# A change to a kernel

A Trainium2 kernel in Tile for eight cores. Each change is traced through the code before it is run; then its result is given, and at the end why.

## The inputs

From the reference program:

~~~python
kernel_name = 'mk_prb_d1_jaxref_r2_f980ef'
~~~

The reference program's inputs, by name, type and shape, before any split over the cores:

~~~text
L0_attn_x: bfloat16 [4, 2048, 512]
L0_attn_W_in: bfloat16 [2048, 512]
L0_attn_conv_w: bfloat16 [1024, 1, 4]
L0_attn_conv_b: bfloat16 [1024]
L0_attn_W_B: bfloat16 [64, 1024]
L0_attn_W_C: bfloat16 [1024, 64]
L0_attn_D_param: bfloat16 [1024]
L0_attn_W_out: bfloat16 [512, 1024]
L0_attn_ln_gamma: bfloat16 [512]
L0_attn_ln_beta: bfloat16 [512]
L0_ffn_gate_w: bfloat16 [8, 512]
L0_ffn_ln_gamma: bfloat16 [512]
L0_ffn_ln_beta: bfloat16 [512]
L0_ffn_fc1s: bfloat16 [8, 2048, 512]
L0_ffn_b1s: bfloat16 [8, 2048]
L0_ffn_fc2s: bfloat16 [8, 512, 2048]
L0_ffn_b2s: bfloat16 [8, 512]
~~~

## The kernel

This version passes the check below.

~~~python
import numpy as np
import ml_dtypes
import concourse.bass as bass
import concourse.tile as tile
from concourse.libnrt import PhysicalAddress, get_dma_mask_from_physical, logical_to_physical_core_id
from concourse import mybir
F32 = mybir.dt.float32
BF16 = mybir.dt.bfloat16
I32 = mybir.dt.int32
U32 = mybir.dt.uint32
ALU = mybir.AluOpType
ACTF = mybir.ActivationFunctionType
AXES = ("core_a", "core_b", "hbm")
GROUP = [list(range(8))]
def input_shard_spec():
    return {
        "L0_ffn_fc1s": (AXES, None, None),
        "L0_ffn_b1s": (AXES, None),
        "L0_ffn_fc2s": (AXES, None, None),
        "L0_ffn_b2s": (AXES, None),
    }
def kernel(tc, ins, outs):
    nc = tc.nc
    x = ins["L0_attn_x"]
    xf = x[:, :, :].flatten_outer_dims()
    out = outs[0][:, :, :].flatten_outer_dims()
    W_in, W_out = ins["L0_attn_W_in"], ins["L0_attn_W_out"]
    W_B, W_C = ins["L0_attn_W_B"], ins["L0_attn_W_C"]
    pid = nc.partition_id()
    P = 128
    pp = np.arange(P)
    tab = {}
    cols = []
    def add(name, a):
        tab[name] = (sum(c.shape[1] for c in cols), a.shape[1])
        cols.append(a.astype(np.float32))
    add("ones", np.ones((P, P)))
    add("tri", (pp[:, None] < pp[None, :]) * 1.0)
    add("ident", np.eye(P))
    add("G", ((pp[:, None] // 8) == np.arange(16)[None, :]) * 1.0)
    NPASS = 7
    add("kstep", np.stack([(pp // 8 + 1) * 16.0 ** -(i + 1) for i in range(NPASS)], 1))
    add("p64", pp[:, None] * 64)
    add("ip1", pp[:, None] + 1 + 128 * np.arange(8)[None, :])
    add("ccol", np.tile(np.arange(64)[None, :], (P, 1)))
    add("mhalf", np.full((P, 8), -0.5))
    cst_np = np.concatenate(cols, 1)
    cst_d = nc.inline_tensor(cst_np, name="cst_tab")
    iota_d = nc.inline_tensor(np.arange(1024, dtype=np.float32)[None, :], name="iota_tab")
    idb_d = nc.inline_tensor(np.eye(P).astype(ml_dtypes.bfloat16), name="idb_tab")
    dec_d = nc.inline_tensor(
        np.tile((0.95 ** np.arange(1, 1025, dtype=np.float64))[None, :], (64, 1)).astype(np.float32), name="dec_tab")
    odd_d = nc.inline_tensor(
        np.tile((np.arange(8) % 2)[:, None], (1, P)).astype(np.float32), name="odd_tab")
    v_all = nc.dram_tensor("v_all", [8192], F32)
    h_all = nc.dram_tensor("h_all", [8, 64], F32)
    CW = (128,) * 4
    CO = (0, 128, 256, 384)
    dense = [nc.dram_tensor(f"dense{i}", [8192, w], BF16) for i, w in enumerate(CW)]
    from contextlib import ExitStack
    with ExitStack() as ctx:
        cp = ctx.enter_context(tc.sbuf_pool(name="const", bufs=1))
        wp = ctx.enter_context(tc.sbuf_pool(name="work", bufs=2))
        ps_t = ctx.enter_context(tc.psum_pool(name="ps_t", bufs=2))
        ps_m = ctx.enter_context(tc.psum_pool(name="ps_m", bufs=4))
        ps_s = ctx.enter_context(tc.psum_pool(name="ps_s", bufs=2))
        warm = cp.tile([1, 2], F32, name="warm")
        nc.vector.memset(warm[:], 0.0)
        nc.scalar.activation(out=warm[:], in_=warm[:], func=ACTF.Silu)
        xo = cp.tile([P, 8, 512], BF16, name="xo")
        xsrc = xf[bass.ds(pid * 1024, 1024), :].rearrange("(p j) d -> p j d", p=P)
        idb = cp.tile([P, P], BF16, name="idb")
        nc.sync.dma_start(out=idb[:], in_=idb_d[:, :])
        wwk = cp.tile([P, 2048], BF16, name="wwk", tag="m4")
        win = wwk[:, 0:1024].rearrange("p (t d) -> p t d", t=2)
        nc.sync.dma_start(out=win, in_=W_in[bass.ds(pid * 256, 256), :].rearrange("(t p) d -> p t d", p=P))
        gw = cp.tile([8, 512], BF16, name="gw")
        nc.sync.dma_start(out=gw[:], in_=ins["L0_ffn_gate_w"][:, :])
        for h in range(2):
            nc.sync.dma_start(out=xo[:, h * 4:h * 4 + 4, :], in_=xsrc[:, h * 4:h * 4 + 4, :])
        cst = cp.tile([P, cst_np.shape[1]], F32, name="cst")
        nc.sync.dma_start(out=cst[:], in_=cst_d[:, :])
        def C(name):
            a, n = tab[name]
            return cst[:, a:a + n]
        halo = cp.tile([3, 512], BF16, name="halo")
        nc.sync.dma_start(out=halo[:], in_=xf[bass.ds((pid // 2) * 2048 + 1021, 3), :])
        odd = cp.tile([P, 1], F32, name="odd")
        nc.sync.dma_start(out=odd[:], in_=odd_d[bass.ds(pid, 1), :].rearrange("a p -> p a"))
        wO = cp.tile([P, 4, P], BF16, name="wO")
        nc.sync.dma_start(out=wO[:], in_=W_out[:, bass.ds(pid * 128, 128)].rearrange("(t p) c -> p t c", p=P))
        prm = cp.tile([40, P], BF16, name="prm")
        nc.sync.dma_start(out=prm[0:8, :], in_=ins["L0_attn_conv_b"][:].rearrange("(a p) -> a p", p=P))
        nc.sync.dma_start(out=prm[8:16, :], in_=ins["L0_attn_D_param"][:].rearrange("(a p) -> a p", p=P))
        nc.sync.dma_start(out=prm[16:32, :], in_=ins["L0_ffn_b1s"][:, :].rearrange("o (a p) -> (o a) p", p=P))
        nc.sync.dma_start(out=prm[32:36, :], in_=ins["L0_ffn_ln_gamma"][:].rearrange("(a p) -> a p", p=P))
        nc.sync.dma_start(out=prm[36:40, :], in_=ins["L0_ffn_ln_beta"][:].rearrange("(a p) -> a p", p=P))
        cwr = cp.tile([8, P, 4], BF16, name="cwr")
        nc.sync.dma_start(out=cwr[:], in_=ins["L0_attn_conv_w"][:, :, :].rearrange("(a p) o k -> a p (o k)", p=P))
        b2r = cp.tile([P, 512], BF16, name="b2r")
        nc.gpsimd.memset(b2r[:], 0.0)
        nc.sync.dma_start(out=b2r[0:1, :], in_=ins["L0_ffn_b2s"][:, :])
        bcw = cp.tile([P, 4096], BF16, name="bcw", tag="cl3")
        wB = bcw[0:64, 0:1024]
        nc.sync.dma_start(out=wB, in_=W_B[:, :])
        wC = bcw[:, 1024:1536].rearrange("p (t s) -> p t s", s=64)
        nc.sync.dma_start(out=wC, in_=W_C[:, :].rearrange("(t p) s -> p t s", p=P))
        lgb = cp.tile([P, 2, 512], BF16, name="lgb")
        nc.sync.dma_start(out=lgb[:, 0, :], in_=ins["L0_attn_ln_gamma"][:].partition_broadcast(P))
        nc.sync.dma_start(out=lgb[:, 1, :], in_=ins["L0_attn_ln_beta"][:].partition_broadcast(P))
        zero = cp.tile([P, 512], BF16, name="zero")
        nc.gpsimd.memset(zero[:], 0.0)
        onesb = cp.tile([P, P], BF16, name="onesb")
        nc.gpsimd.memset(onesb[:], 0.0)
        nc.gpsimd.memset(onesb[0:1, :], 1.0)
        nc.gpsimd.memset(bcw[64:128, 2048:4096], 0.0)
        eps = cp.tile([P, 1], F32, name="eps")
        nc.gpsimd.memset(eps[:], 1e-5)
        c95 = cp.tile([64, 1], F32, name="c95")
        nc.gpsimd.memset(c95[:], 0.95)
        iota = cp.tile([P, 1024], F32, name="iota")
        nc.sync.dma_start(out=iota[:], in_=iota_d[0, :].partition_broadcast(P))
        winb = wwk[:, 1024:2048].rearrange("p (k e) -> p k e", k=4)
        pt = ps_t.tile([P, 4, 2, P], BF16, tag="pt", name="pt")
        for dt in range(4):
            for t in range(2):
                nc.tensor.transpose(pt[:, dt, t, :], win[:, t, dt * 128:(dt + 1) * 128], idb[:])
        nc.scalar.copy(out=winb, in_=pt[:].rearrange("p k t q -> p k (t q)"))
        wot = cp.tile([P, 512], BF16, name="wot")
        pt = ps_t.tile([P, 4, P], BF16, tag="pt", name="pt")
        for t in range(4):
            nc.tensor.transpose(pt[:, t, :], wO[:, t, :], idb[:])
        nc.scalar.copy(out=wot[:], in_=pt[:].rearrange("p t q -> p (t q)"))
        winT = cp.tile([P, 8, 4, 256], BF16, name="winT", tag="big0")
        with tc.collective(replica_groups=GROUP, shared_outs=[winT[:]], sems=1, stream="w") as cc:
            (recv,) = cc.sems
            inc = cc.remote_dma_broadcast_einops(winT[:], winb, remote_sem=recv, repeat="R p k e -> S p R k e")
            wsend = cc.last_trigger
            cc.wait_inc(recv, inc, acquire=[winT[:]])
        def rstd_of(var_ap, shape, tag):
            r = wp.tile(shape, F32, tag=tag, name=tag)
            nc.vector.tensor_scalar(out=r[:], in0=var_ap, scalar1=1e-5, scalar2=None, op0=ALU.add)
            nc.gpsimd.tensor_tensor(out=r[:], in0=r[:], in1=cst[0:shape[0], tab["mhalf"][0]:tab["mhalf"][0] + shape[1]], op=ALU.pow)
            return r
        with tc.high_priority():
            st = cp.tile([P, 8, 6], F32, name="st")
            mv = cp.tile([P, 8, 2], F32, name="mv")
            for j in range(8):
                nc.vector.bn_stats(out=st[:, j, :], in_=xo[:, j, :])
            for j in range(8):
                nc.vector.bn_aggr(out=mv[:, j, :], in_=st[:, j, :])
            with tc.issue_after(wsend.ins):
                rstd = rstd_of(mv[:, :, 1], [P, 8], "rstd")
            sth = cp.tile([3, 6], F32, name="sth")
            mvh = cp.tile([3, 2], F32, name="mvh")
            nc.vector.bn_stats(out=sth[:], in_=halo[:])
            nc.vector.bn_aggr(out=mvh[:], in_=sth[:])
            with tc.issue_after(wsend.ins):
                rh = rstd_of(mvh[:, 1:2], [3, 1], "rh")
            gT = cp.tile([P, 4, 9], BF16, name="gT")
            nc.vector.memset(gT[:, :, 8:9], 1.0)
            pt = ps_t.tile([P, 4, 8], BF16, tag="pt", name="pt")
            for dt in range(4):
                nc.tensor.transpose(pt[:, dt, :], gw[:, dt * 128:(dt + 1) * 128], idb[0:8, 0:8])
            nc.scalar.copy(out=gT[:, :, 0:8], in_=pt[:])
            gsum = cp.tile([P, 8], F32, name="gsum")
            pg = ps_s.tile([P, 8], F32, tag="ps", name="pg")
            onesbb = cp.tile([P, P], BF16, name="onesbb")
            nc.vector.memset(onesbb[:], 1.0)
            for dt in range(4):
                nc.tensor.matmul(pg[:], lhsT=onesbb[:], rhs=gT[:, dt, 0:8], start=dt == 0, stop=dt == 3)
            nc.scalar.copy(out=gsum[:], in_=pg[:])
            xT = cp.tile([P, 4, 1024], BF16, name="xT", tag="x0")
            for dt in range(4):
                pt = ps_t.tile([P, 8, P], BF16, tag="pt", name="pt")
                for j in range(8):
                    nc.tensor.transpose(pt[:, j, :], xo[:, j, dt * 128:(dt + 1) * 128], idb[:])
                eng = nc.scalar.copy
                eng(out=xT[:, dt, :], in_=pt[:].rearrange("p j q -> p (j q)"))
            psc = ps_s.tile([P, 8, 8], F32, tag="ps", name="psc")
            for j in range(8):
                for dt in range(4):
                    nc.tensor.matmul(psc[:, j, :], lhsT=xT[:, dt, j * 128:(j + 1) * 128], rhs=gT[:, dt, 0:8],
                                     start=dt == 0, stop=dt == 3)
            sc = cp.tile([P, 8, 8], F32, name="sc")
            tmp = cp.tile([P, 8, 8], F32, name="tmp")
            nc.vector.tensor_tensor(out=tmp[:], in0=mv[:, :, 0:1].to_broadcast([P, 8, 8]),
                                    in1=gsum[:].unsqueeze(1).to_broadcast([P, 8, 8]), op=ALU.mult)
            nc.vector.tensor_tensor(out=sc[:], in0=psc[:], in1=tmp[:], op=ALU.subtract)
            nc.vector.tensor_tensor(out=sc[:], in0=sc[:], in1=rstd[:].unsqueeze(2).to_broadcast([P, 8, 8]), op=ALU.mult)
            nc.scalar.activation(out=sc[:], in_=sc[:], func=ACTF.Tanh)
            nc.vector.tensor_scalar(out=sc[:], in0=sc[:], scalar1=1.0, scalar2=0.5, op0=ALU.add, op1=ALU.mult)
            vT = cp.tile([8, 1024], F32, name="vT", tag="t4a")
            for h in range(2):
                pv = ps_s.tile([8, 4, P], F32, tag="ps", name="pv")
                for j in range(4):
                    lpv = nc.tensor.transpose(pv[:, j, :], sc[:, h * 4 + j, :], C("ident"))
                nc.vector.tensor_copy(out=vT[:].rearrange("e (q j) -> e j q", j=8)[:, h * 4:(h + 1) * 4, :], in_=pv[:])
            with tc.collective(replica_groups=GROUP, shared_outs=[v_all[:]], sems=1, stream="v") as cc:
                (recv,) = cc.sems
                inc = cc.remote_dma_broadcast_einops(v_all[:], vT[:], remote_sem=recv, rearrange="R S t -> S (R t)")
                vsend = cc.last_trigger
                cc.wait_inc(recv, inc, acquire=[v_all[:]])
        T = cp.tile([P, 129], F32, name="T")
        vA = T[:, 64:128]
        vB = cp.tile([P, 1024], F32, name="vB", tag="t4b")
        with tc.high_priority():
            nc.vector.tensor_copy(out=T[:, 128:129], in_=C("p64"))
            vld = nc.sync.dma_start(out=vB[:], in_=v_all[:].rearrange("(q t) -> q t", q=8).unsqueeze(0).to_broadcast([16, 8, 1024]))
            vld = nc.sync.dma_start(out=vA, in_=v_all[:].rearrange("(p c) -> p c", p=P))
        f2 = cp.tile([P, 4, 2048], BF16, name="f2", tag="nat0")
        def clear(i):
            dmas = []
            w = CW[i]
            for q in range(4):
                dmas.append(nc.sync.dma_start(
                    out=dense[i][q * 2048:(q + 1) * 2048, :].rearrange("(p r) c -> p (r c)", p=P).rearrange("p (a b) -> p a b", b=512),
                    in_=zero[:].unsqueeze(1).to_broadcast([P, w // 32, 512])))
            return dmas
        f1 = cp.tile([P, 16, 512], BF16, name="f1", tag="nat1")
        with tc.issue_after(vld.ins):
            nc.sync.dma_start(out=f1[:], in_=ins["L0_ffn_fc1s"][0].rearrange("(t p) d -> p t d", p=P))
            nc.sync.dma_start(out=f2[:], in_=ins["L0_ffn_fc2s"][0].rearrange("(t p) f -> p t f", p=P))
            lz = (clear(0) + clear(1))[-1]
        xn = cp.tile([P, 8, 512], BF16, name="xn", tag="xn")
        base = xo
        for j in range(8):
            nc.vector.tensor_scalar(out=xn[:, j, :], in0=xo[:, j, :], scalar1=mv[:, j, 0:1], scalar2=rstd[:, j:j + 1],
                                    op0=ALU.subtract, op1=ALU.mult)
        with tc.issue_after(vsend.ins):
            for j in range(8):
                nc.gpsimd.tensor_tensor(out=base[:, j, :], in0=xn[:, j, :], in1=xo[:, j, :], op=ALU.add)
                nc.gpsimd.tensor_tensor(out=base[:, j, :], in0=base[:, j, :], in1=lgb[:, 1, :], op=ALU.add)
        nc.vector.tensor_scalar(out=rh[:], in0=rh[:], scalar1=odd[0:3, :], scalar2=None, op0=ALU.mult)
        xh = cp.tile([3, 512], BF16, name="xh")
        nc.vector.tensor_scalar(out=xh[:], in0=halo[:], scalar1=mvh[:, 0:1], scalar2=rh[:], op0=ALU.subtract, op1=ALU.mult)
        xnT = cp.tile([P, 4, 1024], BF16, name="xnT", tag="x1")
        xhT = cp.tile([P, 4, 3], BF16, name="xhT")
        with tc.issue_after(lpv.ins):
            for dt in range(4):
                pt = ps_t.tile([P, 8, P], BF16, tag="pt", name="pt")
                for j in range(8):
                    nc.tensor.transpose(pt[:, j, :], xn[:, j, dt * 128:(dt + 1) * 128], idb[:])
                (nc.vector.tensor_copy if dt % 2 else nc.scalar.copy)(out=xnT[:, dt, :].rearrange("p (q j) -> p j q", j=8), in_=pt[:])
            pt = ps_t.tile([P, 4, 4], BF16, tag="pt", name="pt")
            for dt in range(4):
                nc.tensor.transpose(pt[:, dt, 0:3], xh[:, dt * 128:(dt + 1) * 128], idb[0:3, 0:3])
            nc.scalar.copy(out=xhT[:], in_=pt[:, :, 0:3])
        pp_ = cp.tile([P, 40], F32, name="pp")
        pt = ps_t.tile([P, 40], BF16, tag="pt", name="pt")
        nc.tensor.transpose(pt[:], prm[:], idb[0:40, 0:40])
        nc.scalar.copy(out=pp_[:], in_=pt[:])
        cb, Dp, b1, ga, be = pp_[:, 0:8], pp_[:, 8:16], pp_[:, 16:32], pp_[:, 32:36], pp_[:, 36:40]
        cw = cp.tile([P, 4, 8], F32, name="cw")
        pt = ps_t.tile([P, 4, 8], BF16, tag="pt", name="pt")
        for k in range(4):
            nc.tensor.transpose(pt[:, k, :], cwr[:, :, k], idb[0:8, 0:8])
        nc.scalar.copy(out=cw[:], in_=pt[:])
        def transpose_rows(dst, src, t0, n_inner, nt, engs):
            for k in range(n_inner):
                pt = ps_t.tile([P, nt, P], BF16, tag="pt", name="pt")
                for t in range(nt):
                    nc.tensor.transpose(pt[:, t, :], src[:, t0 + t, k * 128:(k + 1) * 128], idb[:])
                eng = engs[k % len(engs)]
                eng(out=dst[:, k, t0 * 128:(t0 + nt) * 128], in_=pt[:].rearrange("p t q -> p (t q)"))
        ACP, VCP = nc.scalar.copy, nc.vector.tensor_copy
        def win_t(row, dt):
            return winT[:, row // 256, dt, row % 256:row % 256 + 128]
        sg = cp.tile([P, 8, 1024], BF16, name="sg", tag="sg")
        xi = cp.tile([P, 8, 1028], BF16, name="xi", tag="xi")
        def project(row, c):
            pm = ps_m.tile([P, 512], F32, tag="pm", name="pm")
            for dt in range(4):
                pmm[0] = nc.tensor.matmul(pm[:], lhsT=win_t(row, dt), rhs=xnT[:, dt, c * 512:(c + 1) * 512], start=dt == 0, stop=dt == 3)
            return pm
        def unit(n):
            et, c = n % 16 // 2, n % 2
            pm = project((0 if n < 16 else 1024) + et * 128, c)
            if n < 16:
                nc.scalar.copy(out=xi[:, et, 4 + c * 512:4 + (c + 1) * 512], in_=pm[:])
            else:
                nc.scalar.activation(out=sg[:, et, c * 512:(c + 1) * 512], in_=pm[:], func=ACTF.Silu)
        last = [lpv]
        todo = iter(range(32))
        def units(k):
            with tc.issue_after(last[0].ins):
                for n in [n for _, n in zip(range(k), todo)]:
                    unit(n)
            last[0] = pmm[0]
        pmm = [None]
        ph = ps_s.tile([P, 8, 4], F32, tag="ps", name="ph")
        for et in range(8):
            for dt in range(4):
                nc.tensor.matmul(ph[:, et, 0:3], lhsT=win_t(et * 128, dt), rhs=xhT[:, dt, :], start=dt == 0, stop=dt == 3)
        nc.scalar.copy(out=xi[:, :, 1:4], in_=ph[:, :, 0:3])
        units(4)
        with tc.high_priority():
            lo = cp.tile([P, 1], F32, name="lo")
            nc.vector.memset(lo[:], 0.0)
            for i in range(NPASS):
                thr = wp.tile([P, 1], F32, name="thr")
                nc.vector.tensor_tensor(out=thr[:], in0=lo[:], in1=C("kstep")[:, i:i + 1], op=ALU.add)
                junk = wp.tile([P, 1024], BF16, name="junk", tag="t2", bufs=4)
                cnt = wp.tile([P, 1], F32, name="cnt")
                nc.vector.tensor_scalar(out=junk[:], in0=vB[:], scalar1=thr[:], scalar2=None, op0=ALU.is_ge, op1=ALU.add,
                                        accum_out=cnt[:])
                gc = wp.tile([P, 16], F32, name="gc")
                nc.vector.tensor_scalar(out=gc[:], in0=C("G"), scalar1=cnt[:], scalar2=None, op0=ALU.mult)
                pc = ps_s.tile([P, 16], F32, tag="ps", name="pc")
                with tc.issue_after(last[0].ins):
                    last[0] = nc.tensor.matmul(pc[:], lhsT=C("ones"), rhs=gc[:], start=True, stop=True)
                units(2)
                jk = wp.tile([P, 16], F32, name="jk")
                jj = wp.tile([P, 1], F32, name="jj")
                nc.vector.tensor_scalar(out=jk[:], in0=pc[:], scalar1=1023.5, scalar2=None, op0=ALU.is_ge, op1=ALU.add,
                                        accum_out=jj[:])
                nc.vector.scalar_tensor_tensor(out=lo[:], in0=jj[:], scalar=float(16.0 ** -(i + 1)), in1=lo[:],
                                               op0=ALU.mult, op1=ALU.add)
            gt = cp.tile([P, 64], F32, name="gt")
            eq = cp.tile([P, 64], F32, name="eq")
            c2 = cp.tile([P, 2], F32, name="c2")
            nc.vector.tensor_scalar(out=gt[:], in0=vA, scalar1=lo[:], scalar2=None, op0=ALU.is_gt, op1=ALU.add,
                                    accum_out=c2[:, 0:1])
            nc.vector.tensor_scalar(out=eq[:], in0=vA, scalar1=lo[:], scalar2=None, op0=ALU.is_equal, op1=ALU.add,
                                    accum_out=c2[:, 1:2])
            po = ps_s.tile([P, 1], F32, tag="ps", name="po")
            with tc.issue_after(last[0].ins):
                nc.tensor.matmul(po[:], lhsT=C("ones"), rhs=c2[:, 0:1], start=True, stop=False)
                last[0] = nc.tensor.matmul(po[:], lhsT=C("tri"), rhs=c2[:, 1:2], start=False, stop=True)
            units(1)
            one64 = C("ones")[:, 0:64]
            eqs = cp.tile([P, 64], F32, name="eqs")
            nc.vector.tensor_tensor_scan(out=eqs[:], data0=one64, data1=eq[:], initial=0.0, op0=ALU.mult, op1=ALU.add)
            room = cp.tile([P, 1], F32, name="room")
            nc.vector.tensor_scalar(out=room[:], in0=po[:], scalar1=-1.0, scalar2=1024.5, op0=ALU.mult, op1=ALU.add)
            nc.vector.scalar_tensor_tensor(out=eq[:], in0=eqs[:], scalar=room[:], in1=eq[:], op0=ALU.is_le, op1=ALU.mult)
            sel = gt
            nc.vector.tensor_tensor(out=sel[:], in0=gt[:], in1=eq[:], op=ALU.add)
            rank = eqs
            nc.vector.tensor_tensor_scan(out=rank[:], data0=one64, data1=sel[:], initial=0.0, op0=ALU.mult, op1=ALU.add)
            po = ps_s.tile([P, 1], F32, tag="ps", name="po")
            with tc.issue_after(last[0].ins):
                last[0] = nc.tensor.matmul(po[:], lhsT=C("tri"), rhs=rank[:, 63:64], start=True, stop=True)
            units(2)
            off = cp.tile([P, 2], F32, name="off")
            nc.vector.tensor_copy(out=off[:, 0:1], in_=po[:])
            nc.vector.tensor_tensor(out=off[:, 1:2], in0=off[:, 0:1], in1=rank[:, 63:64], op=ALU.add)
            nc.vector.scalar_tensor_tensor(out=T[:, 0:64], in0=rank[:], scalar=off[:, 0:1], in1=sel[:], op0=ALU.add, op1=ALU.mult)
            M = cp.tile([P, 1024], F32, name="M", tag="m4")
            for h in range(2):
                s = slice(h * 512, h * 512 + 512)
                nc.vector.tensor_scalar(out=M[:, s], in0=iota[:, s], scalar1=off[:, 0:1], scalar2=None, op0=ALU.is_ge)
                nc.vector.scalar_tensor_tensor(out=M[:, s], in0=iota[:, s], scalar=off[:, 1:2], in1=M[:, s], op0=ALU.is_lt, op1=ALU.mult)
            idx = cp.tile([P, 8], I32, name="idx")
            kw = cp.tile([P, 8], F32, name="kw")
            cc_ = cp.tile([P, 8], F32, name="cc_")
            jk2 = cp.tile([P, 64], F32, name="jk2")
            xg = cp.tile([P, 8, 512], BF16, name="xg", tag="x0")
            idxu = idx[:].bitcast(U32)
            Rv = cp.tile([P, 8, 128], F32, name="Rv", tag="t4a")
            for a0 in (0, 2, 4, 6):
                pm = ps_s.tile([P, 2, 129], F32, tag="ps", name="pmx")
                with tc.issue_after(last[0].ins):
                  for a in (0, 1):
                    last[0] = nc.tensor.matmul(pm[:, a, :], lhsT=M[:, (a0 + a) * 128:(a0 + a + 1) * 128], rhs=T[:], start=True, stop=True)
                for a in (0, 1):
                    nc.vector.scalar_tensor_tensor(out=jk2[:], in0=pm[:, a, 0:64], scalar=C("ip1")[:, a0 + a:a0 + a + 1], in1=C("ccol"),
                                                   op0=ALU.is_equal, op1=ALU.mult, accum_out=cc_[:, a0 + a:a0 + a + 1])
                lidx = nc.vector.tensor_tensor(out=idx[:, a0:a0 + 2], in0=cc_[:, a0:a0 + 2], in1=pm[:, :, 128], op=ALU.add)
                for a in (a0, a0 + 1):
                    gat = nc.gpsimd.indirect_dma_start(out=xg[:, a, :], out_offset=None, in_=xf,
                                                       in_offset=bass.IndirectOffsetOnAxis(ap=idxu[:, a:a + 1], axis=0),
                                                       oob_is_err=False)
                nc.scalar.copy(out=Rv[:, a0:a0 + 2, :], in_=pm[:, :, 0:128])
        f1T = cp.tile([P, 4, 2048], BF16, name="f1T", tag="big1")
        for g in range(8):
            units(2)
            with tc.issue_after(last[0].ins):
                pt = ps_t.tile([P, 8, P], BF16, tag="pt", name="pt")
                for t in range(8):
                    last[0] = nc.tensor.transpose(pt[:, t, :], f1[:, g // 4 * 8 + t, g % 4 * 128:(g % 4 + 1) * 128], idb[:])
                nc.scalar.copy(out=f1T[:, g % 4, g // 4 * 1024:(g // 4 + 1) * 1024], in_=pt[:].rearrange("p t q -> p (t q)"))
        with tc.issue_after(lz.ins):
            for d in clear(2) + clear(3):
                tc.add_manual_dep(d.ins, gat.ins.name, mybir.DependencyInfo(mybir.DependencyClass.Sync, mybir.DependencyReason.DATA),
                                  reason="the gathers first")
        u = xi[:, :, 4:1028]
        with tc.issue_after(lidx.ins):
            for et in range(8):
                for c in (1, 0):
                    acc = wp.tile([P, 512], F32, name="acc", tag="t2", bufs=4)
                    o = 1 + c * 512
                    nc.vector.tensor_scalar(out=acc[:], in0=xi[:, et, o:o + 512], scalar1=cw[:, 0, et:et + 1], scalar2=cb[:, et:et + 1],
                                            op0=ALU.mult, op1=ALU.add)
                    for k in range(1, 4):
                        nc.vector.scalar_tensor_tensor(out=acc[:], in0=xi[:, et, o + k:o + k + 512], scalar=cw[:, k, et:et + 1],
                                                       in1=acc[:], op0=ALU.mult, op1=ALU.add)
                    th = wp.tile([P, 512], BF16, name="th")
                    nc.scalar.activation(out=th[:], in_=acc[:], func=ACTF.Tanh, scale=0.5)
                    nc.vector.tensor_scalar(out=th[:], in0=th[:], scalar1=1.0, scalar2=None, op0=ALU.add)
                    lcv = nc.gpsimd.tensor_tensor(out=u[:, et, c * 512:(c + 1) * 512], in0=th[:], in1=acc[:], op=ALU.mult)
        Dh = cp.tile([P, 8], F32, name="Dh")
        nc.vector.tensor_scalar(out=Dh[:], in0=Dp, scalar1=0.5, scalar2=None, op0=ALU.mult)
        yg = xg
        yT = cp.tile([P, 4, 1024], BF16, name="yT", tag="x1")
        sg2 = cp.tile([P, 8, 6], F32, name="sg2")
        mv2 = cp.tile([P, 8, 2], F32, name="mv2")
        r2 = cp.tile([P, 8], F32, name="r2")
        with tc.high_priority():
            for h in range(2):
                hs_ = slice(h * 4, h * 4 + 4)
                with tc.issue_after(lidx.ins):
                    for a in range(h * 4, h * 4 + 4):
                        nc.vector.bn_stats(out=sg2[:, a, :], in_=xg[:, a, :])
                        nc.vector.bn_aggr(out=mv2[:, a, :], in_=sg2[:, a, :])
                nc.vector.tensor_scalar(out=r2[:, hs_], in0=mv2[:, hs_, 1], scalar1=1.0 + 1e-5, scalar2=1e-10, op0=ALU.mult, op1=ALU.add)
                nc.gpsimd.tensor_tensor(out=r2[:, hs_], in0=r2[:, hs_], in1=C("mhalf")[:, hs_], op=ALU.pow)
                for a in range(h * 4, h * 4 + 4):
                    nc.vector.tensor_scalar(out=yg[:, a, :], in0=xg[:, a, :], scalar1=mv2[:, a, 0:1], scalar2=r2[:, a:a + 1],
                                            op0=ALU.subtract, op1=ALU.mult)
        def expert_in(h):
            with tc.high_priority(), tc.issue_after(last[0].ins):
                for dt in range(4):
                    pt = ps_t.tile([P, 4, P], BF16, tag="pt", name="pt")
                    for a in range(4):
                        nc.tensor.transpose(pt[:, a, :], yg[:, h * 4 + a, dt * 128:(dt + 1) * 128], idb[:])
                    o, i_ = yT[:, dt, h * 512:(h + 1) * 512], pt[:].rearrange("p a q -> p (a q)")
                    if dt % 2:
                        nc.vector.tensor_scalar(out=o, in0=i_, scalar1=ga[:, dt:dt + 1], scalar2=be[:, dt:dt + 1], op0=ALU.mult, op1=ALU.add)
                    else:
                        nc.scalar.activation(out=o, in_=i_, func=ACTF.Identity, scale=ga[:, dt:dt + 1], bias=be[:, dt:dt + 1])
        for a in range(8):
            nc.vector.scalar_tensor_tensor(out=jk2[:], in0=Rv[:, a, 0:64], scalar=C("ip1")[:, a:a + 1], in1=Rv[:, a, 64:128],
                                           op0=ALU.is_equal, op1=ALU.mult, accum_out=kw[:, a:a + 1])
        f2T = cp.tile([P, 16, 512], BF16, name="f2T", tag="f2T")
        hTs = [cp.tile([P, 8, 1024], BF16, name="hTa", tag="big0")]
        def expert1(ft, c):
            pm = ps_m.tile([P, 512], F32, tag="pm", name="pm")
            for dt in range(4):
                mm = nc.tensor.matmul(pm[:], lhsT=f1T[:, dt, ft * 128:(ft + 1) * 128], rhs=yT[:, dt, c * 512:(c + 1) * 512],
                                      start=dt == 0, stop=dt == 3)
            nc.scalar.activation(out=hTs[ft // 8][:, ft % 8, c * 512:(c + 1) * 512], in_=pm[:], func=ACTF.Gelu_apprx_tanh,
                                 bias=b1[:, ft:ft + 1])
            return mm
        def fc2_t(g):
            pt = ps_t.tile([P, 2, 512], BF16, tag="pt", name="pt")
            for h in range(2):
                for t in range(4):
                    ft = g * 2 + h
                    nc.tensor.transpose(pt[:, h, t * 128:(t + 1) * 128], f2[:, t, ft * 128:(ft + 1) * 128], idb[:])
            ACP(out=f2T[:, g * 2:g * 2 + 2, :], in_=pt[:])
        expert_in(0)
        for c in range(2):
            for ft in range(8):
                last[0] = expert1(ft, c)
                if ft % 2:
                    fc2_t(c * 4 + ft // 2)
                if (ft, c) == (4, 0):
                    expert_in(1)
        hTs.append(cp.tile([P, 8, 1024], BF16, name="hTb", tag="nat0"))
        for ft in range(8, 16):
            for c in range(2):
                expert1(ft, c)
        with tc.high_priority():
            wBT = bcw[:, 1536:2048].rearrange("p (t s) -> p t s", s=64)
            pt = ps_t.tile([P, 8, 64], BF16, tag="pt", name="pt")
            for t in range(8):
                nc.tensor.transpose(pt[:, t, :], wB[:, t * 128:(t + 1) * 128], idb[0:64, 0:64])
            VCP(out=wBT, in_=pt[:])
            wCT = bcw[0:64, 2048:3072]
            pt = ps_t.tile([64, 8, P], BF16, tag="pt", name="pt")
            for t in range(8):
                nc.tensor.transpose(pt[:, t, :], wC[:, t, :], idb[:])
            VCP(out=wCT, in_=pt[:].rearrange("s t q -> s (t q)"))
            bu = cp.tile([64, 1024], F32, name="bu", tag="t4a")
            for c in range(2):
                pm = ps_m.tile([64, 512], F32, tag="pm", name="pm")
                for et in range(8):
                    nc.tensor.matmul(pm[:], lhsT=wBT[:, et, :], rhs=u[:, et, c * 512:(c + 1) * 512], start=et == 0, stop=et == 7)
                nc.vector.tensor_scalar(out=bu[:, c * 512:(c + 1) * 512], in0=pm[:], scalar1=0.025, scalar2=None, op0=ALU.mult)
            hs = bu
            nc.vector.tensor_tensor_scan(out=hs[:], data0=c95[:].to_broadcast([64, 1024]), data1=bu[:], initial=0.0,
                                         op0=ALU.mult, op1=ALU.add)
            phe = ps_s.tile([1, 64], F32, tag="ps", name="phe")
            nc.tensor.matmul(phe[:], lhsT=hs[:, 1023:1024], rhs=cst[0:64, tab["ident"][0]:tab["ident"][0] + 64], start=True, stop=True)
            hrow = cp.tile([1, 64], F32, name="hrow")
            nc.vector.tensor_copy(out=hrow[:], in_=phe[:])
            with tc.collective(replica_groups=GROUP, shared_outs=[h_all[:, :]], sems=1, stream="h") as cc:
                (recv,) = cc.sems
                inc = cc.remote_dma_broadcast_einops(h_all[:, :], hrow[:], remote_sem=recv, repeat="R o s -> S (R o) s")
                hsend = cc.last_trigger
                cc.wait_inc(recv, inc, acquire=[h_all[:, :]])
            dec = cp.tile([64, 1024], F32, name="dec", tag="t4b")
            nc.sync.dma_start(out=dec[:], in_=dec_d[:, :])
            car = cp.tile([64, 1], F32, name="car")
            nc.sync.dma_start(out=car[:], in_=h_all[bass.ds((pid // 2) * 2, 1), :].rearrange("a s -> s a"))
            nc.vector.tensor_scalar(out=car[:], in0=car[:], scalar1=odd[0:64, :], scalar2=None, op0=ALU.mult)
            hsb = bcw[0:64, 3072:4096]
            nc.vector.scalar_tensor_tensor(out=hsb, in0=dec[:], scalar=car[:], in1=hs[:], op0=ALU.mult, op1=ALU.add)
        woT = cp.tile([P, 8, 512], BF16, name="woT", tag="x1")
        with tc.issue_after(hsend.ins):
            with tc.collective(replica_groups=GROUP, shared_outs=[woT[:]], sems=1, stream="wo") as cc:
                (recv,) = cc.sems
                inc = cc.remote_dma_broadcast_einops(woT[:], wot[:], remote_sem=recv, repeat="R p d -> S p R d")
                cc.wait_inc(recv, inc, acquire=[woT[:]])
        arv = {}
        ocp = []
        scat = {}
        def expert2(h, a):
            w, o = CW[h], CO[h]
            pm = ps_m.tile([P, w], F32, tag="pm", name="pm")
            for ft in range(16):
                nc.tensor.matmul(pm[:], lhsT=hTs[ft // 8][:, ft % 8, a * 128:(a + 1) * 128], rhs=f2T[:, ft, o:o + w],
                                 start=ft == 0, stop=False)
            nc.tensor.matmul(pm[:], lhsT=onesb[:], rhs=b2r[:, o:o + w], start=False, stop=True)
            oo = wp.tile([P, 128], BF16, name="oo", bufs=8)
            ocp.append(nc.scalar.activation(out=oo[:, 0:w], in_=pm[:], func=ACTF.Copy, scale=kw[:, a:a + 1]))
            sct = nc.gpsimd.indirect_dma_start(out=dense[h][:, :], out_offset=bass.IndirectOffsetOnAxis(ap=idxu[:, a:a + 1], axis=0),
                                               in_=oo[:, 0:w], in_offset=None, oob_is_err=False)
            for one in scat.setdefault(h, []):
                tc.declare_no_dep(sct.ins, one.ins, reason="a list names a token once, so its rows do not overlap")
            scat[h].append(sct)
        def exchange(h):
            w = CW[h]
            for g, tag in enumerate((("big1",), ("nat1",), ("sg",), ("big1",))[h]):
                n = 8
                t = cp.tile([P, 8, n, w], BF16, name=f"arv{h}{g}", tag=tag)
                arv[h, g] = t
                with tc.collective(replica_groups=GROUP, shared_outs=[t[:]], sems=1, stream=f"a{h}{g}") as cc:
                    (recv,) = cc.sems
                    inc = cc.remote_dma_broadcast_einops(
                        t[:], dense[h][:, :].rearrange("(s p j) c -> s p j c", p=P, j=8)[:, :, g * n:(g + 1) * n, :],
                        remote_sem=recv, rearrange="R S p j c -> S p R j c")
                    cc.wait_inc(recv, inc, acquire=[t[:]])
        yy = u
        ylast = []
        def state_out(et):
            for c in range(2):
                pm = ps_m.tile([P, 512], F32, tag="pm", name="pm")
                nc.tensor.matmul(pm[:], lhsT=bcw[:, 2048 + et * 128:2048 + (et + 1) * 128], rhs=bcw[:, 3072 + c * 512:3072 + (c + 1) * 512], start=True, stop=True)
                s = slice(c * 512, (c + 1) * 512)
                nc.vector.scalar_tensor_tensor(out=yy[:, et, s], in0=u[:, et, s], scalar=Dh[:, et:et + 1], in1=pm[:],
                                               op0=ALU.mult, op1=ALU.add)
                ylast.append(nc.vector.tensor_tensor(out=yy[:, et, s], in0=yy[:, et, s], in1=sg[:, et, s], op=ALU.mult))
        def presum(i, q):
            A = arv[i, 0][:, :, q * 4:q * 4 + 4, :].rearrange("p r j c -> p r (j c)")
            for n in (4, 2, 1):
                nc.vector.tensor_tensor(out=A[:, 0:n], in0=A[:, 0:n], in1=A[:, n:2 * n], op=ALU.add)
            part = base[:, q * 4:q * 4 + 4, i * 128:i * 128 + 128]
            nc.vector.tensor_tensor(out=part, in0=arv[i, 0][:, 0, q * 4:q * 4 + 4, :], in1=part, op=ALU.add)
        ets = iter(range(8))
        with tc.manual_schedule(engines={mybir.EngineType.PE}):
            for h in range(4):
                for a in range(8):
                    expert2(h, a)
                    if (h, a) in ((0, 6), (0, 7), (1, 1), (1, 2), (1, 4), (1, 5), (1, 7), (2, 0)):
                        state_out(next(ets))
                    if h == 3 and a in (0, 1):
                        with tc.issue_after(ylast[-1].ins):
                            presum(0, a)
                exchange(h)
        with tc.issue_after(ylast[-1].ins):
            presum(1, 0)
            presum(1, 1)
        stz = cp.tile([P, 8, 6], F32, name="stz")
        mvz = cp.tile([P, 8, 2], F32, name="mvz")
        rss = {}
        with tc.issue_after(ocp[2].ins):
            nc.scalar.activation(out=warm[:], in_=warm[:], func=ACTF.Sqrt)
        def attend(j):
            if j % 2 == 0:
                rss[j // 2] = wp.tile([P, 2, 256], BF16, name="rs", bufs=4)
            pm = ps_m.tile([P, 512], F32, tag="pm", name="pm")
            for ct in range(8):
                nc.tensor.matmul(pm[:], lhsT=yy[:, ct, :].rearrange("p (q j) -> p j q", j=8)[:, j, :], rhs=woT[:, ct, :],
                                 start=ct == 0, stop=False)
            nc.tensor.matmul(pm[:], lhsT=idb[:], rhs=xn[:, j, :], start=False, stop=True)
            nc.vector.bn_stats(out=stz[:, j, :], in_=pm[:])
            nc.vector.bn_aggr(out=mvz[:, j, :], in_=stz[:, j, :])
            sd = wp.tile([P, 1], F32, name="sd")
            nc.scalar.activation(out=sd[:], in_=mvz[:, j, 1:2], func=ACTF.Sqrt, bias=eps[:])
            rz = wp.tile([P, 1], F32, name="rz")
            nc.vector.reciprocal(out=rz[:], in_=sd[:])
            nb = wp.tile([P, 1], F32, name="nb")
            nc.vector.scalar_tensor_tensor(out=nb[:], in0=mvz[:, j, 0:1], scalar=-1.0, in1=rz[:], op0=ALU.mult, op1=ALU.mult)
            zn = wp.tile([P, 512], BF16, name="zn")
            nc.scalar.activation(out=zn[:], in_=pm[:], func=ACTF.Identity, scale=rz[:], bias=nb[:])
            nc.vector.tensor_tensor(out=zn[:], in0=zn[:], in1=lgb[:, 0, :], op=ALU.mult)
            nc.vector.tensor_tensor(out=rss[j // 2][:, j % 2, :], in0=zn[:, 0:256], in1=base[:, j, 0:256], op=ALU.add)
            nc.vector.tensor_tensor(out=base[:, j, 256:512], in0=zn[:, 256:512], in1=base[:, j, 256:512], op=ALU.add)
        big = {}
        place = {(0, 0): ("nat0", 0), (0, 1): ("nat0", 1), (0, 2): ("f2T", 0), (0, 3): ("f2T", 1),
                 (1, 0): ("big0", 0), (1, 1): ("big0", 1), (1, 2): ("nat1", 0), (1, 3): ("nat1", 1)}
        def col_of(h, k):
            tag, n = place[h, k]
            if tag not in big:
                big[tag] = cp.tile([P, 2, 8, 512], BF16, name=f"col_{tag}", tag=tag)
            return big[tag][:, n]
        def combine(h, k):
            if h == 0:
                rs = rss[k]
            else:
                rs = wp.tile([P, 2, 256], BF16, name="rt", bufs=4)
                pm = ps_m.tile([P, 2, 256], F32, tag="pm", name="pm")
                for i in (2, 3):
                    for r in range(8):
                        nc.tensor.matmul(pm[:, :, (i - 2) * 128:(i - 1) * 128], lhsT=idb[:], rhs=arv[i, 0][:, r, k * 2:k * 2 + 2, :],
                                         start=r == 0, stop=r == 7)
                nc.vector.tensor_tensor(out=rs[:], in0=pm[:], in1=base[:, k * 2:k * 2 + 2, 256:512], op=ALU.add)
            col = col_of(h, k)
            ov = out.rearrange("(r p j) c -> p r j c", p=P, j=8)[:, :, k * 2:k * 2 + 2, h * 256:(h + 1) * 256]
            with tc.collective(replica_groups=GROUP, shared_outs=[col], sems=1, stream=f"c{h}{k}") as cc:
                (recv,) = cc.sems
                for arm in tc.SwitchCoreId([mybir.EngineType.Pool, mybir.EngineType.SP]):
                    lg = arm.logical
                    rank = lg % 8
                    pas = [logical_to_physical_core_id(lg - rank + i, arm.node_id_4 & 1, trn_type="TRN2") for i in range(8)]
                    me, to = pas[rank], pas[0]
                    dst = PhysicalAddress.from_phys(to)
                    if rank:
                        cc.remote_dma(col[:, rank, :], rs[:].rearrange("p j c -> p (j c)"), remote_sem=recv, pid=dst.pnc, routing_id=arm.pa.rid,
                                      dma_engine_mask=get_dma_mask_from_physical(me, to))
                    else:
                        cc.wait_entry_barrier(synchronizes=[col])
                        n = sum(bin(get_dma_mask_from_physical(i, to)).count("1") for i in pas[1:])
                        cc.wait_inc(recv, n, acquire=[col])
                        nc.sync.dma_start(out=ov[:, 0], in_=rs[:])
                        for jj in range(2):
                            nc.sync.dma_start(out=ov[:, 1:8, jj], in_=col[:, 1:8, jj * 256:(jj + 1) * 256])
        for step in ("a0", "a1", "c00", "a2", "a3", "c01", "a4", "c10", "c11", "a5", "c02", "c12", "a6", "a7", "c03", "c13"):
            if step[0] == "a":
                attend(int(step[1]))
            else:
                combine(int(step[1]), int(step[2]))
~~~

## The check

Each version is built for the chip and then run in the instruction-level simulator with its race detector on. The run must end, and the outputs must be finite and agree with the reference within bounds. A version can fail by a data race, a semaphore race, a deadlock, NaN or inf, wrong values, a read of memory that it has not written, or a refusal by the build. The simulator fills memory that was never written with NaN and refuses most reads of bytes that still belong to an earlier tile. Tile gives a tile its slot at its first write; tiles of one tag take their slots in the order in which the code first writes them, while other ready work may be reordered; a deadlock over slots is found when the kernel is built. The race detector takes semaphore waits and drains, with what follows from them, as order. Queue order serves between TensorE's matmuls and transposes, except in the row-tile case below; on another engine it does not order a compute instruction's write after an earlier compute instruction's read, whatever the distance. It also counts as data races, when nothing orders them, two engines on one PSUM bank and 32-partition quadrant, reads included; two matmuls from different row tiles of one tiling mode into one bank and quadrant; and two Pool instructions in which different Q7 cores both read or both write the same 16 partitions, the cores being counted from each operand's start partition. A wait on an engine's compute instruction covers its earlier compute instructions. Most reads of SBUF or PSUM bytes last written under another tensor's name are refused, padding included.

## Change 1, to the kernel above

~~~diff
--- before.py
+++ after.py
@@ -287,6 +287,13 @@
                 for n in [n for _, n in zip(range(k), todo)]:
                     unit(n)
             last[0] = pmm[0]
+        f1T = cp.tile([P, 4, 2048], BF16, name="f1T", tag="big1")
+        def fc1_t(g):
+            with tc.issue_after(last[0].ins):
+                pt = ps_t.tile([P, 8, P], BF16, tag="pt", name="pt")
+                for t in range(8):
+                    last[0] = nc.tensor.transpose(pt[:, t, :], f1[:, g // 4 * 8 + t, g % 4 * 128:(g % 4 + 1) * 128], idb[:])
+                nc.scalar.copy(out=f1T[:, g % 4, g // 4 * 1024:(g // 4 + 1) * 1024], in_=pt[:].rearrange("p t q -> p (t q)"))
         pmm = [None]
         ph = ps_s.tile([P, 8, 4], F32, tag="ps", name="ph")
         for et in range(8):
@@ -310,6 +317,8 @@
                 with tc.issue_after(last[0].ins):
                     last[0] = nc.tensor.matmul(pc[:], lhsT=C("ones"), rhs=gc[:], start=True, stop=True)
                 units(2)
+                if i:
+                    fc1_t(i - 1)
                 jk = wp.tile([P, 16], F32, name="jk")
                 jj = wp.tile([P, 1], F32, name="jj")
                 nc.vector.tensor_scalar(out=jk[:], in0=pc[:], scalar1=1023.5, scalar2=None, op0=ALU.is_ge, op1=ALU.add,
@@ -372,14 +381,10 @@
                                                        in_offset=bass.IndirectOffsetOnAxis(ap=idxu[:, a:a + 1], axis=0),
                                                        oob_is_err=False)
                 nc.scalar.copy(out=Rv[:, a0:a0 + 2, :], in_=pm[:, :, 0:128])
-        f1T = cp.tile([P, 4, 2048], BF16, name="f1T", tag="big1")
-        for g in range(8):
-            units(2)
-            with tc.issue_after(last[0].ins):
-                pt = ps_t.tile([P, 8, P], BF16, tag="pt", name="pt")
-                for t in range(8):
-                    last[0] = nc.tensor.transpose(pt[:, t, :], f1[:, g // 4 * 8 + t, g % 4 * 128:(g % 4 + 1) * 128], idb[:])
-                nc.scalar.copy(out=f1T[:, g % 4, g // 4 * 1024:(g // 4 + 1) * 1024], in_=pt[:].rearrange("p t q -> p (t q)"))
+        for g in (6, 7):
+            units(3)
+            fc1_t(g)
+        units(1)
         with tc.issue_after(lz.ins):
             for d in clear(2) + clear(3):
                 tc.add_manual_dep(d.ins, gat.ins.name, mybir.DependencyInfo(mybir.DependencyClass.Sync, mybir.DependencyReason.DATA),
@@ -418,17 +423,16 @@
                 for a in range(h * 4, h * 4 + 4):
                     nc.vector.tensor_scalar(out=yg[:, a, :], in0=xg[:, a, :], scalar1=mv2[:, a, 0:1], scalar2=r2[:, a:a + 1],
                                             op0=ALU.subtract, op1=ALU.mult)
-        def expert_in(h):
+        def expert_in(h, dt):
             with tc.high_priority(), tc.issue_after(last[0].ins):
-                for dt in range(4):
-                    pt = ps_t.tile([P, 4, P], BF16, tag="pt", name="pt")
-                    for a in range(4):
-                        nc.tensor.transpose(pt[:, a, :], yg[:, h * 4 + a, dt * 128:(dt + 1) * 128], idb[:])
-                    o, i_ = yT[:, dt, h * 512:(h + 1) * 512], pt[:].rearrange("p a q -> p (a q)")
-                    if dt % 2:
-                        nc.vector.tensor_scalar(out=o, in0=i_, scalar1=ga[:, dt:dt + 1], scalar2=be[:, dt:dt + 1], op0=ALU.mult, op1=ALU.add)
-                    else:
-                        nc.scalar.activation(out=o, in_=i_, func=ACTF.Identity, scale=ga[:, dt:dt + 1], bias=be[:, dt:dt + 1])
+                pt = ps_t.tile([P, 4, P], BF16, tag="pt", name="pt")
+                for a in range(4):
+                    last[0] = nc.tensor.transpose(pt[:, a, :], yg[:, h * 4 + a, dt * 128:(dt + 1) * 128], idb[:])
+                o, i_ = yT[:, dt, h * 512:(h + 1) * 512], pt[:].rearrange("p a q -> p (a q)")
+                if dt % 2:
+                    nc.vector.tensor_scalar(out=o, in0=i_, scalar1=ga[:, dt:dt + 1], scalar2=be[:, dt:dt + 1], op0=ALU.mult, op1=ALU.add)
+                else:
+                    nc.scalar.activation(out=o, in_=i_, func=ACTF.Identity, scale=ga[:, dt:dt + 1], bias=be[:, dt:dt + 1])
         for a in range(8):
             nc.vector.scalar_tensor_tensor(out=jk2[:], in0=Rv[:, a, 0:64], scalar=C("ip1")[:, a:a + 1], in1=Rv[:, a, 64:128],
                                            op0=ALU.is_equal, op1=ALU.mult, accum_out=kw[:, a:a + 1])
@@ -449,14 +453,17 @@
                     ft = g * 2 + h
                     nc.tensor.transpose(pt[:, h, t * 128:(t + 1) * 128], f2[:, t, ft * 128:(ft + 1) * 128], idb[:])
             ACP(out=f2T[:, g * 2:g * 2 + 2, :], in_=pt[:])
-        expert_in(0)
+        for dt in range(4):
+            expert_in(0, dt)
+            units(1)
         for c in range(2):
             for ft in range(8):
-                last[0] = expert1(ft, c)
+                with tc.issue_after(last[0].ins):
+                    last[0] = expert1(ft, c)
                 if ft % 2:
                     fc2_t(c * 4 + ft // 2)
-                if (ft, c) == (4, 0):
-                    expert_in(1)
+                if c == 0 and ft >= 4:
+                    expert_in(1, ft - 4)
         hTs.append(cp.tile([P, 8, 1024], BF16, name="hTb", tag="nat0"))
         for ft in range(8, 16):
             for c in range(2):
~~~

### Trace

1. The hunks in order.
 - `f1T` (tag "big1") and a helper `fc1_t(g)` move ahead of the first units. The helper uses one `pt` of `ps_t`, eight transposes and one ScalarE copy.
 - The threshold loop calls `fc1_t(i - 1)` for i = 1..6.
 - The old loop of eight `units(2)` plus transposes becomes `units(3)`, `fc1_t(6)`, `units(3)`, `fc1_t(7)`, `units(1)`.
 - `expert_in(h)` becomes `expert_in(h, dt)`, one `pt` per call, and now sets `last[0]` to its last transpose.
 - `expert_in(0)` becomes four calls, each followed by `units(1)`.
 - `expert1` is put under `issue_after(last[0].ins)`, and half 1's four `expert_in` calls follow ft = 4, 5, 6, 7 of c = 0.

2. Early `f1T`: is each piece written once, and before use? i = 1 gives g = 0, i = 6 gives g = 5, and g = 6 and 7 come after the gathers. Piece g writes `f1T[:, g % 4, g // 4 * 1024 : ...]`, so g = 0..3 fill the first 1024 columns and g = 4..7 the second. All eight precede `expert1` in the code. The source `f1` is filled by a DMA issued after `vld`; the transposes depend on that DMA through the tile. The other "big1" tiles, `arv` for h = 0 and h = 3, are first written much later. This part closes.

3. `fc1_t` in the threshold loop: can its `pt` get stuck? Two `ps_t` slots exist, and each `pt` here is released by a ScalarE copy that writes `f1T`, whose slot has no earlier tile. The copy waits only for its transposes. The operands are a bf16 PSUM tile of 8 × 128 × 2 = 2048 bytes, one bank, and SBUF bf16, both legal. The name `pmm` is assigned before the first `units` call. Closes.

4. Count of the units. `todo` holds 32 values.
 - Before the threshold loop: 4.
 - In the loop: 7 × 2, making 18.
 - Then `units(1)` makes 19 and `units(2)` makes 21.
 - Previously eight `units(2)` followed, enough for the last 11, so every unit was written before `expert_in`.
 - Now 3 + 3 + 1 brings the total to 28. The remaining units 28, 29, 30 and 31 come one each after `expert_in(0, 0)`, `(0, 1)`, `(0, 2)` and `(0, 3)`.
 All 32 are still done, so `sg` is complete. What changes is the order of the last four against `yT`.

5. What do units 28..31 read? `n >= 16` selects rows 1024 + et * 128, with et = 6, 6, 7, 7 and c = 0, 1, 0, 1. `project` uses `rhs=xnT[:, dt, c * 512:(c + 1) * 512]`. So every one of the four reads `xnT`, a tile with `tag="x1"` in pool `cp`, and `cp` has bufs=1.

6. What else has tag "x1"? Next in the code, `yT = cp.tile([P, 4, 1024], BF16, name="yT", tag="x1")`; `woT` has it too, much later. Its first write is in `expert_in(0, 0)`: dt = 0 is even, so it is the ScalarE `activation` with `out=yT[:, 0, 0:512]`. A tile takes its slot at its first write, and the single slot is free only once all accessors of `xnT` are done, units 28..31 included. So that activation waits for the matmuls of unit 31.

7. Does that wait alone close a cycle? Unit 28 runs under `issue_after(last[0].ins)`, where `last[0]` is the last transpose of `expert_in(0, 0)`, not the activation. Those transposes read `yg` and write a `pt`; they need no `yT`. So unit 28 can issue. `expert_in(0, 1)` takes the second `ps_t` slot and its transposes can issue too, after unit 28; then unit 29 issues. No cycle so far.

8. Middle trip, `expert_in(0, 2)`. Its `pt` is the third `pt` in a row. Between the three calls no other `pt` is created, since a unit uses only `ps_m`. With bufs=2 the third needs the slot of the first or the second.
 - The first `pt` is read by `nc.scalar.activation(out=o, in_=i_, ...)` of dt = 0, which writes `yT`.
 - The second is read by the VectorE `tensor_scalar` of dt = 1, which also writes `yT`.
 - Both writes wait for the "x1" slot, held by `xnT` until units 30 and 31 have read it.

9. Can units 30 and 31 run before the transposes of `expert_in(0, 2)`? Unit 30 is emitted by the `units(1)` that follows `expert_in(0, 2)`, under `issue_after(last[0].ins)`, and that call has set `last[0]` to its own last transpose. The edge keeps the matmuls of unit 30 behind those transposes on the TensorE queue. Unit 31 is behind `expert_in(0, 3)` the same way. So the chain is:
 - transposes (0, 2) wait for a `ps_t` slot;
 - that slot waits for a reader that writes `yT`;
 - `yT` waits for `xnT` to be released;
 - `xnT` waits for units 30 and 31;
 - unit 30 waits behind transposes (0, 2).
 The cycle is complete.

10. Is there a way out through priority or reordering? `high_priority` changes which ready instruction goes first, but none of these is ready. A third `ps_t` slot does not exist: `ps_t` 2, `ps_m` 4 and `ps_s` 2 fill the eight banks per partition that the Trainium skill gives for PSUM. The passing version had all units before `expert_in(0)`, so `xnT` had no later reader and `yT` took the slot at once.

11. The remaining hunk, briefly. Half 1's `expert_in(1, 0..3)` follows ft = 4..7 of c = 0. `expert1(0, 1)` reads `yT[:, dt, 512:1024]` after all four in code order. The `fc2_t` tiles between them are drained by ScalarE copies into `f2T`. Its operands match the old ones. No earlier fault appears there.

12. Weighing. The late units read `xnT` after the code has begun to write its successor `yT` in a one-slot tag, and two `pt` slots cannot hold the three transposes that must come before unit 30. The dependence does not turn on timing, so every schedule meets it, and a deadlock over slots is found while the kernel is built. No data race or wrong value can come first. The forecast is a deadlock.

Verdict before the run: it deadlocks (chance of passing: 3 in 100).

### Result

The version deadlocked.

~~~text
concourse.bass_interp.DeadlockException: Deadlock detected!
Tile arv00_1704 (needed by I-1706, InstRemoteDMABroadcastHostgenTriggerAnt from kernel.py::536) is waiting for a slot of tag 'big1' of pool 'const' (bufs=1); all of that tag's slots are held by f1T_438.
Tile arv20_2132 (needed by I-2134, InstRemoteDMABroadcastHostgenTriggerAnt from kernel.py::536) is waiting for a slot of tag 'sg' of pool 'const' (bufs=1); all of that tag's slots are held by sg_436.
Tile yT_1052 (needed by I-1099, InstActivation from kernel.py::435) is waiting for a slot of tag 'x1' of pool 'const' (bufs=1); all of that tag's slots are held by xnT_377.
Tile pt_1118 (needed by I-1119, InstMatmult from kernel.py::430) is waiting for a slot of tag 'pt' (without tag= or offset=, a tile's tag is its name) of pool 'ps_t' (bufs=2); all of that tag's slots are held by pt_1094, pt_1106.
If the tiles on a line above must be live at the same time, raise bufs= for their tag or give some of them another tag.
Core 0, ins I-1120, InstMatmult from kernel.py::430 deadlocked waiting for instruction I-1119, InstMatmult from kernel.py::430 to start in instruction I-1120
Core 0, ins I-1121, InstMatmult from kernel.py::430 deadlocked waiting for instruction I-1120, InstMatmult from kernel.py::430 to start in instruction I-1121
Core 0, ins I-1123, InstActivation from kernel.py::435 deadlocked waiting for instruction I-1120, InstMatmult from kernel.py::430 to complete in instruction I-1123
Core 0, ins I-1123, InstActivation from kernel.py::435 deadlocked waiting for instruction I-1122, InstMatmult from kernel.py::430 to complete in instruction I-1123
Core 0, ins I-1123, InstActivation from kernel.py::435 deadlocked waiting for instruction I-1121, InstMatmult 
~~~

## Trying a fix

Steps 8 and 9 found it: `pt_1118` (I-1119) is the third `pt`, behind `pt_1094` and `pt_1106`; their readers, I-1099 first, need `yT_1052`, which waits for `xnT_377`, held until units 30 and 31. These units must precede the third call's transposes.

~~~diff
--- before.py
+++ after.py
@@ -456,5 +456,6 @@
         for dt in range(4):
             expert_in(0, dt)
-            units(1)
+            if dt < 2:
+                units(2)
         for c in range(2):
             for ft in range(8):
~~~

Units 28 to 31 now follow the first two calls, whose transposes fill just the two `pt` slots. The units need only `ps_m` and `sg`, so `xnT` is released, `yT` takes its slot and both `pt` tiles drain before the third call. The count stays 32, with no further call to reset `last[0]`; `winT` also loses its readers before `hTa` is written. The remaining risk is an order fault in the reworked `expert1` loop, which the deadlock could have hidden. Chance of passing: 88 in 100.

The patched version passed the check.

The run confirms that the patched version passes the check; it was not run on a chip. The patch cures the fault and gives up the units behind the third and fourth `expert_in(0, dt)` calls. "These units must precede the third call's transposes" holds while `yT` shares `xnT`'s slot and `ps_t` has two slots. By the code, `units(4)` after the first call would be another place; it was not run. The early `fc1_t` calls and the `expert1` order were not tested alone.

## Why change 1 failed

The rule is that a tile takes its slot at its first write, and a slot in a one-slot tag is free when every use of the old tile is done, here when its last reader is. Its first half comes from the statement under the check; the message shows `xnT_377` holding the slot for which `yT_1052` waits. Before the change all 32 units were written ahead of `expert_in(0)`, so no unit stood behind transposes whose `pt` tiles could be drained only into `yT`.

On a chip. The build stops while the instructions are being ordered, so no program exists and nothing reaches a chip.

The trace in hindsight. The verdict before the run was right, and for the cause the message shows. Steps 8 and 9 decided it. The unit count recomputes: 4, 18, 19, 21, 28, then four single units. Step 12 says "two `pt` slots cannot hold the three transposes"; three `pt` tiles is what is meant by step 8, each holding four transposes, so the number of transposes is twelve. The waits of the `arv` tiles on "big1" and "sg" were consequences: the patched version leaves those tags alone and passes.

To carry over. When readers of an old tile are moved among the first writes of its successor in a one-slot tag, check whether the PSUM tiles drained by those writes, with their slot count, must be freed before the remaining readers can issue.
